# A change to a kernel

A Trainium2 kernel in raw Bass. Each change is traced through the code before it is run; then its result is given, and at the end why.

## The inputs

The reference program's inputs, by name, type and shape:

~~~text
x: float32 [100000, 128]
src: int32 [50000]
dst: int32 [50000]
edge_attr_10: float32 [50000, 10]
edge_weight: float32 [50000]
L0_gnn_W1_l: float32 [128, 128]
L0_gnn_b1_l: float32 [128]
L0_gnn_W1_r: float32 [128, 128]
L0_gnn_W2_l: float32 [128, 128]
L0_gnn_b2_l: float32 [128]
L0_gnn_W2_r: float32 [128, 128]
L1_gnn_Wl: float32 [4, 128, 128]
L1_gnn_Wr: float32 [4, 128, 128]
L1_gnn_b: float32 [4, 128]
L2_gnn_W0: float32 [128, 128]
L2_gnn_b0: float32 [128]
L2_gnn_W1: float32 [128, 128]
L2_gnn_b1: float32 [128]
L2_gnn_att: float32 [4, 32]
L2_gnn_scale: float32 [128]
L2_gnn_offset: float32 [128]
L3_gnn_Wq: float32 [128, 128]
L3_gnn_bq: float32 [128]
L3_gnn_Wk: float32 [128, 128]
L3_gnn_bk: float32 [128]
L3_gnn_Wv: float32 [128, 128]
L3_gnn_bv: float32 [128]
L3_gnn_We: float32 [128, 10]
L3_gnn_Wskip: float32 [128, 128]
L3_gnn_bskip: float32 [128]
L3_gnn_gamma: float32 [128]
L3_gnn_beta: float32 [128]
~~~

## The kernel

This version passes the check below. Parts that the changes do not touch are left out, as marked.

~~~python
from contextlib import ExitStack
import concourse.bass as bass
from concourse import mybir
F32 = mybir.dt.float32
I32 = mybir.dt.int32
U8 = mybir.dt.uint8
BF16 = mybir.dt.bfloat16
F16 = mybir.dt.float16
ALU = mybir.AluOpType
ACT = mybir.ActivationFunctionType
AX_X = mybir.AxisListType.X
P = 128
RPP = 4
GROUP = P * RPP
UNIT = 2 * GROUP
CPB = 4
BLOCK = P * CPB
BIG = 1e30
LN_EPS = 1e-5
LOW_BITS = 9
DIGITS = 1 << LOW_BITS
# ... lines 22 to 34 stand in the diff
    E = io["src"].shape[0]
    D = io["x"].shape[1]
    EDIM = io["edge_attr_10"].shape[1]
    HEADS, HDIM = io["L2_gnn_att"].shape
    assert D == P and HEADS * HDIM == D
    Stage.every = []
    UNITS = N // UNIT
    TAILP = (N - UNITS * UNIT - GROUP) // RPP
    assert UNITS * UNIT + GROUP + TAILP * RPP == N and 0 < TAILP <= P
    BLOCKS = -(-E // BLOCK)
# ... lines 45 to 48 left out
    RESTE = E - FULLB * BLOCK
    assert FULLB == BLOCKS - 1 and 1 < RESTE < BLOCK
    NOWHERE = 1 << 17
    assert N <= NOWHERE and NOWHERE >> LOW_BITS < DIGITS
# ... lines 53 to 59 stand in the diff
    v1 = [io["L1_gnn_Wr"][k] for k in range(4)]
    c1 = [io["L1_gnn_b"][k:k + 1, :] for k in range(4)]
    def row(v):
        return v.unsqueeze(0)
    ROUNDS = [
        (SAGE, "norm", x_in, None, node_a, io["L0_gnn_W1_l"], io["L0_gnn_W1_r"], row(io["L0_gnn_b1_l"])),
        (SAGE, "norm_ln", node_a, x_in, node_x, io["L0_gnn_W2_l"], io["L0_gnn_W2_r"], row(io["L0_gnn_b2_l"])),
        (SAGE, "relu", node_x, None, node_a, w1[0], v1[0], c1[0]),
        (SAGE, "relu", node_a, None, node_b, w1[1], v1[1], c1[1]),
        (SAGE, "relu", node_b, None, node_a, w1[2], v1[2], c1[2]),
        (SAGE, "relu_ln", node_a, node_x, node_b, w1[3], v1[3], c1[3]),
# ... lines 71 to 73 left out
    NR = len(ROUNDS)
# ... lines 75 to 79 left out
    all_dense = list(range(NR))
    all_store = list(range(NR + 1))
    tails = {k: [r for r in range(NR) if ROUNDS[r][1] == k] for k in ("norm", "norm_ln", "relu", "relu_ln", "gat", "tr")}
    norm_rounds = tails["norm"] + tails["norm_ln"]
# ... lines 84 to 89 stand in the diff
        def sb2(name, shape, dt=F32):
            return [sb(f"{name}{k}", shape, dt) for k in range(2)]
        def sem(name):
# ... lines 93 to 102 stand in the diff
        attr_dram = nc.dram_tensor("attr_dram", [EPAD, EDIM], F32).ap()
        ident = sb("ident", [P, P])
        score_ones = sb("score_ones", [P, P])
        head_mask = sb("head_mask", [P, P])
# ... lines 107 to 125 left out
        scale_bc, offset_bc = sb("scale_bc", [P, P]), sb("offset_bc", [P, P])
# ... lines 127 to 177 left out
        attr_t = sb2("attr_t", [EDIM, BLOCK])
        wt_bc = sb2("wt_bc", [P, BLOCK])
        start_neg = sb2("start_neg", [P, BLOCK + 1])
        logit_raw = sb2("logit_raw", [P, BLOCK])
        logit = sb2("logit", [P, BLOCK])
        gdst_t = prod = logit
        full_max = sb2("full_max", [P, BLOCK])
        msg = full_max
        expd = sb2("expd", [P, BLOCK])
        carry = sb2("carry", [P, 4])
# ... lines 188 to 194 stand in the diff
        small = sb("small", [P, 6, 2 * RPP])
        small2 = sb("small2", [P, 6, 2 * RPP])
        spark = sb("spark", [1, 2])
        st6, mv = sb("st6", [P, 2 * RPP, 6]), sb("mv", [P, 2 * RPP, 2])
        pe_bank = [ctx.enter_context(nc.psum_tensor(f"edge_bank{k}", [P, BLOCK], F32)) for k in range(4)]
        ht_bank = [ctx.enter_context(nc.psum_tensor(f"ht_bank{k}", [P, GROUP], F32)) for k in range(2)]
        o_bank = [ctx.enter_context(nc.psum_tensor(f"o_bank{k}", [P, GROUP], F32)) for k in range(2)]
        filled, loaded, prep, prep_pe, prep_act, prep_pool = (sem(n) for n in ("filled", "loaded", "prep", "prep_pe", "prep_act", "prep_pool"))
        zeroed, keep_out, keep_in, padded, tables_done = (sem(n) for n in ("zeroed", "keep_out", "keep_in", "padded", "tables_done"))
        key_ready = sem("key_ready")
        ends_in = sem("ends_in")
        keep_ready = sem("keep_ready")
        att_ready = sem("att_ready")
        last_start, first_start = sem("last_start"), sem("first_start")
        last_start_t, first_start_t = sem("last_start_t"), sem("first_start_t")
        tab_ready, tab_t = sem("tab_ready"), sem("tab_t")
        tab_used = sem("tab_used")
        sort_ready, sort_t, sort_used = sem("sort_ready"), sem("sort_t"), sem("sort_used")
        hot = sem("hot")
        counted = [sem(f"counted{k}") for k in range(CPB)]
        ranked, placed = sem("ranked"), sem("placed")
        slot_ready = [sem(f"slot_ready{q}") for q in range(2)]
        rec_out = [sem(f"rec_out{q}") for q in range(2)]
        rec_in = sem("rec_in")
        bn_var, bn_coef = sem("bn_var"), sem("bn_coef")
        pool_turn, sp_turn, dve_turn = sem("pool_turn"), sem("sp_turn"), sem("dve_turn")
        gidx_ready = Stage([sem(f"gidx_ready{q}") for q in range(2)], all_edges, PAIRS + 1)
# ... lines 222 to 247 left out
        mm_ready = unit_stage("mm_ready", all_store)
        sum_ready = unit_stage("sum_ready", all_dense)
        sq_ready = unit_stage("sq_ready", norm_rounds)
        ss_ready = unit_stage("ss_ready", norm_rounds)
        nrm_ready = both_stage("nrm_ready", norm_rounds)
        t1_ready = unit_stage("t1_ready", t1_rounds)
        t2_ready = unit_stage("t2_ready", ln_rounds)
        var_ready = both_stage("var_ready", ln_rounds)
        sd_ready = both_stage("sd_ready", ln_rounds)
        gvar_ready = both_stage("gvar_ready", tails["gat"])
# ... lines 258 to 266 stand in the diff
        scale_step = sem("scale_step")
        edge_steps = sem("edge_steps")
        unit_steps = sem("unit_steps")
        class Steps:
            def __init__(self, dve, semaphore, base, count, iteration, per=None):
                per = count if per is None else per
                self.dve, self.sem, self.value, self.n, self.count = dve, semaphore, base + iteration * per, 0, count
            def mark(self, instruction):
                instruction.then_inc(self.sem, 1)
                self.n += 1
            def wait(self):
                self.dve.wait_ge(self.sem, self.value + self.n)
            def done(self, instruction):
                self.mark(instruction)
                self.wait()
            def end(self):
# ... lines 283 to 288 stand in the diff
                p = width(u, s)
                return t[first:first + p * RPP].rearrange("(p j) f -> p (j f)", j=RPP)
            return unit_rows(t)[bass.ds(u, 1), s].rearrange("o p f -> (o p) f")
        def width(u, s):
            return TAILP if isinstance(u, int) and u == UNITS and s == 1 else P
        def flat(t, p=P):
            return t[0:p].rearrange("p j f -> p (j f)")
        def bc_rows(t, p):
            return t[0:p].unsqueeze(1).to_broadcast([p, RPP, P])
# ... lines 298 to 339 left out
        def _(sp):
            sp.wait_ge(filled, FILLS)
            dst, src = io["dst"], io["src"]
            def load(to, of):
                sp.dma_start(to, of).then_inc(loaded, 16)
# ... lines 345 to 391 left out
            for r in range(NR):
                kind, tail, h_of, res_of, _, _, _, _ = ROUNDS[r]
                if r > 0:
                    for s in range(2):
                        sp.wait_ge(stored[s], stored.at(r, 0))
                        sp.sem_inc(sp_turn, 1)
# ... lines 398 to 406 left out
                def load_weights(i, q, r=r):
                    sp.wait_ge(sums_ready[q], sums_ready.at(r, i))
                    sp.sem_inc(sp_turn, 1)
                    sp.dma_start(wt_bc[q][:], weight_v[bass.ds(i, 1), q].to_broadcast([P, BLOCK])).then_inc(extra_in[q], 16)
                def load_attr(i, r=r):
                    for q in range(2):
                        sp.wait_ge(at_ready[q], at_ready.at(r, i))
                        sp.sem_inc(sp_turn, 1)
                        sp.dma_start(attr[q][:], attr_v[bass.ds(i, 1), q].rearrange("o p k f -> (o p) k f")).then_inc(extra_in[q], 16)
                def before_units(i, r=r):
                    for q in range(2):
                        sp.wait_ge(scattered[q], scattered.at(r, i))
                    sp.sem_inc(sp_turn, 1)
                def load_h(u, r=r, h_of=h_of):
                    for s in range(2):
                        sp.wait_ge(htp_ready[s], htp_ready.at(r, u))
                        sp.sem_inc(sp_turn, 1)
                        sp.dma_start(flat(h_in[s], width(u, s)), group_dram(h_of, u, s)).then_inc(h_loaded[s], 16)
                def unit(u, r=r, res_of=res_of):
                    for s in range(2):
                        sp.wait_ge(sum_ready[s], sum_ready.at(r, u))
                        sp.sem_inc(sp_turn, 1)
                        sp.dma_start(flat(agg_in[s], width(u, s)), group_dram(agg[order(r)], u, s)).then_inc(agg_loaded[s], 16)
                    if res_of is not None:
                        for s in range(2):
                            sp.wait_ge(t2_ready[s], t2_ready.at(r, u))
                            sp.sem_inc(sp_turn, 1)
                            sp.dma_start(flat(res_in[s], width(u, s)), group_dram(res_of, u, s)).then_inc(res_loaded[s], 16)
# ... lines 435 to 444 left out
            for s in range(2):
                sp.wait_ge(stored[s], stored.at(r, 0))
                sp.sem_inc(sp_turn, 1)
            def out_unit(u, turn):
                for s in range(2):
                    sp.wait_ge(t2_ready[s], t2_ready.at(r, u))
                    sp.sem_inc(sp_turn, 1)
                    sp.dma_start(flat(agg_in[s], width(u, s)), group_dram(node_x, u, s)).then_inc(agg_loaded[s], 16)
# ... lines 453 to 458 left out
        def _(pool):
# ... lines 460 to 471 left out
            for n in range(2):
                with pool.Fori(0, PAIRS) as i:
                    for q in range(2):
                        pool.wait_ge(slot_ready[q], n * PAIRS + i + 2)
                        pool.sem_inc(pool_turn, 1)
# ... lines 477 to 481 left out
            for r in range(NR):
                kind, _, h_of, _, _, _, _, _ = ROUNDS[r]
                if r > 0:
                    for s in range(2):
                        pool.wait_ge(stored[s], stored.at(r, 0))
                def gathers(q, r=r, kind=kind, h_of=h_of):
                    for k in range(CPB):
                        pool.indirect_dma_start(gath[q][:, k, :], None, h_of,
                                                bass.IndirectOffsetOnAxis(g_idx[q][:, k:k + 1], 0)).then_inc(gathered[q], 16)
# ... lines 491 to 537 left out
        def _(pe):
# ... lines 539 to 548 left out
            def transposed(tables, semaphore):
                for t, bank in tables:
                    for k in range(CPB):
                        last = pe.transpose(bank[:, k * BLOCKS:(k + 1) * BLOCKS], t[:, k * P:(k + 1) * P],
# ... lines 553 to 558 left out
            for t in range(2):
# ... lines 560 to 565 left out
                for n in range(2):
# ... lines 567 to 574 left out
                    for m in range(2):
                        for first in range(0, width_n, P):
                            last = min(first + P, width_n)
# ... lines 578 to 612 left out
            for r in range(NR):
                kind, tail = ROUNDS[r][0:2]
                def sage_pair(i, r=r):
                    for q in range(2):
                        pe.wait_ge(gathered[q], gathered.at(r, i + 1))
                        pe.wait_ge(run_ready[q], run_ready.at(r, i))
                        for k in range(CPB):
                            last = pe.transpose(pe_bank[q][:, k * P:(k + 1) * P], gath[q][:, k, :], ident[:])
                        last.then_inc(gt_ready[q], 1)
                    for q in range(2):
                        pe.wait_ge(run_ready[q], run_ready.at(r, i + 1))
                        pe.wait_ge(y_ready[q], y_ready.at(r, i))
                        for k in range(CPB):
                            last = pe.matmul(pe_bank[2 + q][:, k * P:(k + 1) * P], run[q][:, k * P:(k + 1) * P],
                                             w_l[r][:], start=True, stop=True, skip_group_check=True)
                        last.then_inc(yp_ready[q], 1)
                def rows_out(i, q, r):
# ... lines 630 to 632 left out
                    for k in range(CPB):
                        last = pe.matmul(pe_bank[2 + q][:, k * HEADS:(k + 1) * HEADS], den[q][:, k * P:(k + 1) * P],
                                         head_pick[:], start=True, stop=True, skip_group_check=True)
                    last.then_inc(yp_ready[q], 1)
                def gat_front(i, q, r=r):
                    pe.wait_ge(gathered[q], gathered.at(r, i + 1))
                    pe.wait_ge(y_ready[q], y_ready.at(r, i))
                    for k in range(CPB):
                        last = pe.transpose(pe_bank[q][:, k * P:(k + 1) * P], gath[q][:, k, :], ident[:])
                    last.then_inc(gt_ready[q], 1)
# ... lines 643 to 645 left out
                def tr_front(i, q, r=r):
# ... lines 647 to 651 left out
                    for k in range(CPB):
                        last = pe.transpose(pe_bank[2 + q][:, k * P:(k + 1) * P], gath_d[q][:, k, :], ident[:])
                    last.then_inc(gt_ready[q], 1)
                    pe.wait_ge(extra_in[q], extra_in.at(r, i + 1))
                    pe.wait_ge(gts_ready[q], gts_ready.at(r, i + 1))
                    for k in range(CPB):
                        last = pe.transpose(pe_bank[q][0:EDIM, k * P:(k + 1) * P], attr[q][:, k, :], ident[:])
                    last.then_inc(at_ready[q], 1)
# ... lines 660 to 686 left out
                def front(u, r=r, tail=tail):
                    for s in range(2):
# ... lines 689 to 693 left out
                        for j in range(RPP):
                            last = pe.transpose(ht_bank[s][:, j * P:j * P + p], h_in[s][0:p, j, :], ident[0:p, 0:p])
                        last.then_inc(htp_ready[s], 1)
                    for s in range(2):
# ... lines 698 to 702 left out
                        for j in range(RPP):
                            last = pe.matmul(o_bank[s][0:p, j * P:(j + 1) * P], h_t[s][:, j, 0:p], w_r[r][:],
                                             start=False, stop=j == RPP - 1, skip_group_check=True)
                        last.then_inc(mm_ready[s], 1)
                def unit(u, r=r, tail=tail):
                    if not isinstance(u, int) or u + 1 <= UNITS:
                        front(u + 1)
                    if tail == "tr":
                        for s in range(2):
                            p = width(u, s)
                            pe.wait_ge(out_ready[s], out_ready.at(r, u + 1))
                            if not isinstance(u, int) or u + 1 <= UNITS:
                                pe.wait_ge(ht_ready[s], ht_ready.at(r, u + 2))
                            for j in range(RPP):
                                last = pe.transpose(ht_bank[s][:, j * P:j * P + p], h_out[s][0:p, j, :], ident[0:p, 0:p])
                            last.then_inc(hot_ready[s], 1)
# ... lines 719 to 728 left out
            def out_front(u):
                for s in range(2):
# ... lines 731 to 733 left out
                    for j in range(RPP):
                        last = pe.transpose(ht_bank[s][:, j * P:j * P + p], h_in[s][0:p, j, :], ident[0:p, 0:p])
                    last.then_inc(htp_ready[s], 1)
                for s in range(2):
                    p = width(u, s)
                    pe.wait_ge(ht_ready[s], ht_ready.at(r, u + 1))
                    pe.wait_ge(t2_ready[s], t2_ready.at(r, u))
                    for j in range(RPP):
                        last = pe.transpose(o_bank[s][0:p, j * P:(j + 1) * P], h_t[s][:, j, 0:p], ident[:])
                    last.then_inc(mm_ready[s], 1)
# ... lines 744 to 747 left out
        def _(act):
# ... lines 749 to 752 left out
            for to, bank, col in ([(w0_t, pe_bank[0], 0), (w_r[R_GAT], pe_bank[0], P), (wq_t, pe_bank[1], 0),
                                                 (wk_t, pe_bank[1], P), (wv_t, pe_bank[2], 0), (w_r[R_TR], pe_bank[2], P)]):
                act.wait_ge(prep_pe, 7)
                act.activation(to[:], bank[:, col:col + P], ACT.Copy).then_inc(prep_act, 1)
            act.activation(we_t[:], pe_bank[3][0:EDIM, 0:P], ACT.Copy).then_inc(prep_act, 1)
            act.wait_ge(prep_pe, 8)
            act.activation(w_att[:], o_bank[0][:, 0:P], ACT.Copy).then_inc(prep_act, 1)
            act.activation(cols[:, C_BATT:C_BATT + 1], o_bank[0][:, P:P + 1], ACT.Copy).then_inc(prep_act, 1)
# ... lines 761 to 766 stand in the diff
                        act.wait_ge(yp_ready[q], yp_ready.at(r, i + 1))
                        act.wait_ge(scattered[q], scattered.at(r, i))
                        for k in range(CPB):
                            last = act.activation(y_rows[q][:, k, :], pe_bank[2 + q][:, k * P:(k + 1) * P], ACT.Copy,
                                                  scale=inv[:, bass.ds(2 * i + q, 1), k])
                        last.then_inc(y_ready[q], 1)
                def start_marks(i, q, r):
                    act.wait_ge(shift_ready[q], shift_ready.at(r, i))
                    act.activation(start_neg[q][:, 0:BLOCK], keep[:, bass.ds((2 * i + q) * BLOCK, BLOCK)], ACT.Copy,
                                   scale=BIG, bias=-BIG).then_inc(neg_ready[q], 1)
# ... lines 777 to 780 left out
                def gat_front(i, q, r=r):
# ... lines 782 to 786 left out
                    act.activation(logit_raw[q][:], pe_bank[q][:], ACT.Identity,
                                   bias=cols[:, C_BATT:C_BATT + 1]).then_inc(raw_ready[q], 1)
# ... lines 789 to 794 left out
                def tr_keys(i, q, r=r):
# ... lines 796 to 799 left out
                    act.activation(logit_raw[q][:], pe_bank[q][:], ACT.Identity,
                                   bias=cols[:, C_BK:C_BK + 1]).then_inc(raw_ready[q], 1)
# ... lines 802 to 823 left out
                def store(u, s, r, h_to):
                    act.wait_ge(out_ready[s], out_ready.at(r, u + 1))
                    act.dma_start(group_dram(h_to, u, s), flat(h_out[s], width(u, s))).then_inc(stored[s], 16)
# ... lines 827 to 833 left out
                def unit(u, r=r, tail=tail, h_to=h_to):
# ... lines 835 to 837 left out
                    if tail in ("norm", "norm_ln"):
                        for s in range(2):
                            p = width(u, s)
                            act.wait_ge(sum_ready[s], sum_ready.at(r, u + 1))
                            act.activation(sq[s][0:p], total[s][0:p], ACT.Square).then_inc(sq_ready[s], 1)
                            if tail == "norm_ln":
                                act.activation(t1[s][0:p], total[s][0:p], ACT.Relu).then_inc(t1_ready[s], 1)
                    if tail in ("relu", "tr"):
                        for s in range(2):
                            p = width(u, s)
                            act.wait_ge(sum_ready[s], sum_ready.at(r, u + 1))
                            act.wait_ge(stored[s], stored.at(r, u))
                            if tail == "tr":
                                act.wait_ge(hot_ready[s], hot_ready.at(r, u))
                            act.activation(h_out[s][0:p], total[s][0:p], ACT.Relu).then_inc(out_ready[s], 1)
                    if tail == "gat":
                        for s in range(2):
                            p = width(u, s)
                            act.wait_ge(sum_ready[s], sum_ready.at(r, u + 1))
# ... lines 857 to 866 stand in the diff
                        for s in range(2):
                            p = width(u, s)
# ... lines 869 to 884 stand in the diff
                def normalised(u, s, r, of=t2, turn=0):
                    p = width(u, s)
                    act.wait_ge(rs_ready[0], rs_ready.at(r, u + 1))
                    act.wait_ge(stored[s], stored.at(r, u))
                    for j in range(RPP):
                        last = act.activation(h_out[s][0:p, j, :], of[s][0:p, j, :], ACT.Identity,
                                              scale=small2[0:p, 2 + 2 * turn, s * RPP + j:s * RPP + j + 1],
                                              bias=small2[0:p, 3 + 2 * turn, s * RPP + j:s * RPP + j + 1])
                    last.then_inc(out_ready[s], 1)
                def fetch(function, before):
                    act.wait_ge(fetched, before + 1)
# ... lines 896 to 902 left out
                if kind == GAT:
                    for q in range(2):
                        gat_front(0, q)
# ... lines 906 to 911 stand in the diff
            act.wait_ge(bn_coef, 1)
            def out_front(u):
                for s in range(2):
                    p = width(u, s)
                    act.wait_ge(htp_ready[s], htp_ready.at(r, u + 1))
                    act.wait_ge(mm_ready[s], mm_ready.at(r, u))
                    act.activation(h_t[s][:, :, 0:p], ht_bank[s][:].rearrange("p (j n) -> p j n", j=RPP)[:, :, 0:p],
                                   ACT.Identity, scale=bn_work[:, 4:5], bias=bn_work[:, 5:6]).then_inc(ht_ready[s], 1)
            def finished(u, turn):
# ... lines 921 to 933 left out
            for s in range(2):
                act.wait_ge(stored[s], stored.at(r, UNITS + 1))
        @block.vector
        def _(dve):
# ... lines 938 to 944 left out
            def done(instruction):
                instruction.then_inc(prep, 1)
                n[0] += 1
                dve.wait_ge(prep, n[0])
# ... lines 949 to 955 left out
                dve.memset(idx[q][:, BLOCKS:BLOCKS + 2, :], 0)
            dve.memset(before_f[:], float(NW + 1))
            dve.memset(after_f[:], float(NW))
# ... lines 959 to 964 stand in the diff
            done(dve.memset(carry_row[:], 0.0))
            dve.wait_ge(loaded, 16 * len(LOADS))
            done(dve.tensor_scalar(att_rep[:], head_mask[:], cols[:, C_ATT:C_ATT + 1], None, ALU.mult))
            dve.sem_inc(att_ready, 1)
            dve.wait_ge(prep_pool, 8)
            for part in range(3):
                done(dve.tensor_copy(b_low[:], b_rep[:]))
                done(dve.tensor_copy(b_wide[:], b_low[:]))
                if part == 0:
                    done(dve.tensor_scalar(b_parts[:], b_wide[:], ident[0:3, 0:1], None, ALU.mult))
# ... lines 975 to 983 left out
            def build_tables(t):
                dve.sem_inc(key_ready, 1)
# ... lines 986 to 991 left out
                dve.sem_inc(keep_ready, 1)
# ... lines 993 to 997 left out
                if t == 0:
# ... lines 999 to 1001 left out
                    dve.sem_inc(last_start, 1)
# ... lines 1003 to 1005 left out
                    dve.sem_inc(first_start, 1)
# ... lines 1007 to 1012 left out
                dve.sem_inc(tab_ready, 1)
# ... lines 1014 to 1023 left out
                dve.sem_inc(tab_used, 1)
            build_tables(0)
            for semaphore in (*counted, placed, *slot_ready):
                dve.sem_inc(semaphore, 1)
            for n_pass in range(2):
# ... lines 1029 to 1035 left out
                dve.sem_inc(sort_ready, 1)
# ... lines 1037 to 1040 left out
                dve.sem_inc(sort_used, 1)
# ... lines 1042 to 1053 left out
                def place_pair(i, final):
                    for q in range(2):
                        b = 2 * i + q
                        for k in range(CPB):
# ... lines 1058 to 1062 left out
                            dve.tensor_tensor_reduce(picked[:, 0:width_n], onehot[k][:, 0:width_n], pe_bank[2 + k % 2][:, 0:width_n],
                                                     1.0, 0.0, ALU.mult, ALU.add, place_f[:, k:k + 1]).then_inc(placed, 1)
# ... lines 1065 to 1084 left out
            for stage in Stage.every:
                for semaphore in stage.sems:
                    if stage.step == 1:
                        dve.sem_inc(semaphore, 1)
            dve.sem_inc(fetched, 1)
            dve.sem_inc(edge_steps, 1)
            dve.sem_inc(unit_steps, 1)
            dve.sem_inc(tables_done, 1)
            esteps, usteps = 1, 1
# ... lines 1094 to 1100 stand in the diff
                    dve.tensor_copy(g_idx[q][:], idx[order(r)][:, q, 0:2 * CPB]).then_inc(gidx_ready[q], 1)
                def next_gather(i, q, r):
                    dve.wait_ge(gathered[q], gathered.at(r, i + 1))
                    if ROUNDS[r][0] == TR:
                        dve.wait_ge(gathered_d[q], gathered_d.at(r, i + 1))
                    dve.tensor_copy(g_idx[q][:], idx[order(r)][:, bass.ds(2 * i + 2 + q, 1), 0:2 * CPB].rearrange("p o k -> p (o k)")
                                    ).then_inc(gidx_ready[q], 1)
                def next_scatter(i, q, r):
                    dve.wait_ge(scattered[q], scattered.at(r, i))
                    dve.tensor_copy(s_idx[q][:], idx[order(r)][:, bass.ds(2 * i + q, 1), 2 * CPB:3 * CPB].rearrange("p o k -> p (o k)")
# ... lines 1111 to 1113 left out
                def sage_pair(i, r=r):
                    for q in range(2):
# ... lines 1116 to 1119 left out
                        dve.tensor_tensor_scan(run[q][:], keep_of(i, q), pe_bank[q][:], run[1 - q][:, BLOCK - 1:BLOCK],
                                               ALU.mult, ALU.add).then_inc(run_ready[q], 1)
                        next_scatter(i, q, r)
                def maxima(i, q, r, st, logits):
                    before = 1 - q
# ... lines 1125 to 1133 left out
                def sums(i, q, r, st, values, bias_col, weighted_by):
                    before = 1 - q
# ... lines 1136 to 1148 left out
                    dve.tensor_tensor_scan(num[q][:], keep_of(i, q), msg[q][:], carry[q][:, 3:4], ALU.mult,
                                           ALU.add).then_inc(sums_ready[q], 1)
                def divided_rows(i, q, r, st):
# ... lines 1152 to 1155 left out
                    dve.tensor_tensor(y_rows[q][:].rearrange("p k (h d) -> p (k h) d", h=HEADS),
                                      pe_bank[q][:].rearrange("p (n d) -> p n d", d=HDIM),
                                      den_inv[q][:, 1].unsqueeze(2).to_broadcast([P, CPB * HEADS, HDIM]),
                                      ALU.mult).then_inc(y_ready[q], 1)
# ... lines 1160 to 1190 left out
                def tr_product(i, q, r=r):
                    dve.wait_ge(raw_ready[q], raw_ready.at(r, i + 1))
                    dve.scalar_tensor_tensor(prod[q][:], pe_bank[2 + q][:], cols[:, C_BQ:C_BQ + 1], logit_raw[q][:],
                                             ALU.add, ALU.mult).then_inc(prod_ready[q], 1)
# ... lines 1195 to 1204 left out
                def tr_pair(i, r=r, base=esteps, per=eper):
# ... lines 1206 to 1212 left out
                    if not (isinstance(i, int) and i == PAIRS - 1):
                        tr_product(i + 1, 0)
                    rows_done(i, 1, st)
                    st.end()
                def statistics(st, u, of, ready):
# ... lines 1218 to 1225 stand in the diff
                        p = width(u, s)
# ... lines 1227 to 1241 stand in the diff
                    for s in range(2):
                        p = width(u, s)
                        dve.wait_ge(mm_ready[s], mm_ready.at(r, u + 1))
                        dve.wait_ge(agg_loaded[s], agg_loaded.at(r, u + 1))
# ... lines 1246 to 1251 stand in the diff
                            dve.wait_ge(sq_ready[s], sq_ready.at(r, u + 1))
                            dve.tensor_reduce(small[0:p, 0, s * RPP:(s + 1) * RPP], sq[s][0:p], AX_X, ALU.add).then_inc(ss_ready[s], 1)
                        dve.wait_ge(nrm_ready[0], nrm_ready.at(r, u + 1))
                        st.done(dve.tensor_scalar(small[:, 2, :], small[:, 1, :], 1e-12, None, ALU.max))
                        st.done(dve.reciprocal(small[:, 5, :], small[:, 2, :]))
                        for s in range(2):
                            p = width(u, s)
                            if tail == "norm":
                                dve.wait_ge(stored[s], stored.at(r, u))
                                for j in range(RPP):
                                    last = dve.tensor_scalar(h_out[s][0:p, j, :], total[s][0:p, j, :], small[0:p, 5, s * RPP + j:s * RPP + j + 1],
                                                             0.0, ALU.mult, ALU.max)
                                last.then_inc(out_ready[s], 1)
                            else:
                                dve.wait_ge(t1_ready[s], t1_ready.at(r, u + 1))
# ... lines 1267 to 1273 stand in the diff
                        for s in range(2):
                            p = width(u, s)
# ... lines 1276 to 1287 stand in the diff
                        dve.scalar_tensor_tensor(small2[:, 0, :], mv[:, :, 0], -1.0, small[:, 2, :],
                                                 ALU.mult, ALU.mult).then_inc(grs_ready[0], 1)
                        for s in range(2):
                            p = width(u, s)
                            dve.wait_ge(res_loaded[s], res_loaded.at(r, u + 1))
                            st.mark(dve.tensor_tensor(res_in[s][0:p], res_in[s][0:p], bc_rows(offset_bc, p), ALU.add))
# ... lines 1294 to 1303 stand in the diff
                            g = 2 * u + s
                            dve.wait_ge(hot_ready[s], hot_ready.at(r, u + 1))
                            place = bn_stat[:, g, :] if isinstance(u, int) else bn_stat[:, bass.ds(g, 1), :].rearrange("p o c -> p (o c)")
                            dve.bn_stats(place, ht_bank[s][:].rearrange("p (j n) -> p j n", j=RPP)[:, :, 0:p]).then_inc(bn_ready[s], 1)
                    st.end()
                if kind == GAT:
                    gat_first()
# ... lines 1311 to 1316 stand in the diff
                dve.wait_ge(bn_ready[s], bn_ready.at(R_TR, UNITS + 1))
            done(dve.bn_aggr(bn_work[:, 0:2], bn_stat[:].rearrange("p g c -> p (g c)")))
            done(dve.tensor_scalar(bn_work[:, 2:3], bn_work[:, 1:2], 1e-5, None, ALU.add))
            dve.sem_inc(bn_var, 1)
            dve.wait_ge(prep_act, 10)
            done(dve.reciprocal(bn_work[:, 6:7], bn_work[:, 3:4]))
            done(dve.tensor_tensor(bn_work[:, 4:5], cols[:, C_GAMMA:C_GAMMA + 1], bn_work[:, 6:7], ALU.mult))
            done(dve.tensor_tensor(bn_work[:, 7:8], bn_work[:, 0:1], bn_work[:, 4:5], ALU.mult))
            done(dve.tensor_tensor(bn_work[:, 5:6], cols[:, C_BETA:C_BETA + 1], bn_work[:, 7:8], ALU.subtract))
            dve.sem_inc(bn_coef, 1)
            r = R_OUT
            oper = 2
            def out_scales(u, turn):
                scale = small2[:, 2 + 2 * turn, :]
                dve.wait_ge(sd_ready[0], sd_ready.at(r, u + 1))
                dve.reciprocal(scale, small[:, 4, :]).then_inc(scale_step, 1)
                dve.wait_ge(scale_step, u + 1)
                dve.scalar_tensor_tensor(small2[:, 3 + 2 * turn, :], mv[:, :, 0], -1.0, scale, ALU.mult, ALU.mult
                                         ).then_inc(rs_ready[0], 1)
            def out_unit(u, turn):
                st = Steps(dve, unit_steps, usteps, oper, u)
                of = (t2, total)[turn]
                for s in range(2):
                    p = width(u, s)
                    dve.wait_ge(mm_ready[s], mm_ready.at(r, u + 1))
                    dve.wait_ge(agg_loaded[s], agg_loaded.at(r, u + 1))
                    dve.wait_ge(out_ready[s], out_ready.at(r, u - 1))
                    dve.tensor_tensor(flat(of[s], p), o_bank[s][0:p, :], flat(agg_in[s], p), ALU.add).then_inc(t2_ready[s], 1)
                if not isinstance(u, int) or u > 0:
                    out_scales(u - 1, 1 - turn)
                def ready(s):
# ... lines 1348 to 1354 stand in the diff
            out_scales(UNITS, UNITS % 2)
_INS = ["x", "src", "dst", "edge_attr_10", "edge_weight", "L0_gnn_W1_l", "L0_gnn_b1_l", "L0_gnn_W1_r", "L0_gnn_W2_l",
        "L0_gnn_b2_l", "L0_gnn_W2_r", "L1_gnn_Wl", "L1_gnn_Wr", "L1_gnn_b", "L2_gnn_W0", "L2_gnn_b0", "L2_gnn_W1",
        "L2_gnn_b1", "L2_gnn_att", "L2_gnn_scale", "L2_gnn_offset", "L3_gnn_Wq", "L3_gnn_bq", "L3_gnn_Wk", "L3_gnn_bk",
        "L3_gnn_Wv", "L3_gnn_bv", "L3_gnn_We", "L3_gnn_Wskip", "L3_gnn_bskip", "L3_gnn_gamma", "L3_gnn_beta"]
def kernel(**inputs):
# ... lines 1361 to 1365 left out
    for name in _INS:
        a = _np.ascontiguousarray(inputs[name])
        arrays[f"in_{name}_dram"] = a
        io[name] = nc.dram_tensor(f"in_{name}_dram", a.shape, mybir.dt.from_np(a.dtype), kind="ExternalInput").ap()
# ... lines 1370 to 1373 left out
~~~

## The check

Each version is built for the chip and then run in the instruction-level simulator with its race detector on. The run must end, and the outputs must be finite and agree with the reference within bounds. A version can fail by a data race, a semaphore race, a deadlock, NaN or inf, wrong values, a read of memory that it has not written, or a refusal by the build. The simulator fills memory that was never written with NaN and refuses most reads of bytes that still belong to an earlier tile. The race detector takes semaphore waits and drains, with what follows from them, as order. Queue order serves between TensorE's matmuls and transposes, except in the row-tile case below; on another engine it does not order a compute instruction's write after an earlier compute instruction's read, whatever the distance. It also counts as data races, when nothing orders them, two engines on one PSUM bank and 32-partition quadrant, reads included; two matmuls from different row tiles of one tiling mode into one bank and quadrant; and two Pool instructions in which different Q7 cores both read or both write the same 16 partitions, the cores being counted from each operand's start partition. A wait on an engine's compute instruction covers its earlier compute instructions. Most reads of SBUF or PSUM bytes last written under another tensor's name are refused, padding included.

## Change 1, to the kernel above

~~~diff
--- before.py
+++ after.py
@@ -22,13 +22,13 @@
 REC = 4
 class Stage:
     every = []
-    def __init__(self, sems, rounds, per_round, step=1):
-        self.sems, self.rounds, self.per_round, self.step = sems, rounds, per_round, step
+    def __init__(self, sems, rounds, per_round, step=1, longer=()):
+        self.sems, self.rounds, self.per_round, self.step, self.longer = sems, rounds, per_round, step, longer
         Stage.every.append(self)
     def __getitem__(self, slot):
         return self.sems[slot]
     def at(self, r, n):
-        before = len([x for x in self.rounds if x < r]) * self.per_round
+        before = len([x for x in self.rounds if x < r]) * self.per_round + len([x for x in self.longer if x < r])
         return (n + before) * self.step + (self.step == 1)
 def gnn_kernel(nc, io, out):
     N = io["x"].shape[0]
@@ -53,7 +53,11 @@
     WIDTHS = [DIGITS, (NOWHERE >> LOW_BITS) + 8]
     SHIFT = UNIT.bit_length() - 1
     SAGE, GAT, TR = "sage", "gat", "tr"
-    dram = {n: nc.dram_tensor(n, [N, D], F32).ap() for n in ("node_a", "node_b", "node_x", "agg0", "agg1")}
+    SLOTS = 128
+    assert UNITS + 1 < SLOTS
+    roomy = {n: nc.dram_tensor(n, [SLOTS * UNIT, D], F32).ap() for n in ("node_a", "node_b", "node_x")}
+    dram = {n: roomy[n][0:N] for n in roomy}
+    dram.update({n: nc.dram_tensor(n, [N, D], F32).ap() for n in ("agg0", "agg1")})
     x_in, node_a, node_b, node_x = io["x"], dram["node_a"], dram["node_b"], dram["node_x"]
     agg = [dram["agg0"], dram["agg1"]]
     w1 = [io["L1_gnn_Wl"][k] for k in range(4)]
@@ -84,6 +88,8 @@
     t1_rounds = tails["norm_ln"] + tails["gat"]
     ln_rounds = sorted(tails["norm_ln"] + tails["relu_ln"] + tails["gat"] + [R_OUT])
     res_rounds = sorted(tails["norm_ln"] + tails["relu_ln"] + tails["gat"])
+    BEHIND = ("norm_ln", "relu_ln", "gat")
+    behind_rounds = sorted(r for k in BEHIND for r in tails[k])
     with ExitStack() as ctx:
         def sb(name, shape, dt=F32):
             return ctx.enter_context(nc.sbuf_tensor(name, shape, dt))
@@ -93,10 +99,10 @@
             return ctx.enter_context(nc.semaphore(name))
         def edge_stage(name, rounds, step=1):
             return Stage([sem(f"{name}{k}") for k in range(2)], rounds, PAIRS, step)
-        def both_stage(name, rounds):
-            return Stage([sem(name)], rounds, UNITS + 1)
-        def unit_stage(name, rounds, step=1):
-            return Stage([sem(f"{name}{k}") for k in range(2)], rounds, UNITS + 1, step)
+        def both_stage(name, rounds, longer=()):
+            return Stage([sem(name)], rounds, UNITS + 1, 1, longer)
+        def unit_stage(name, rounds, step=1, longer=()):
+            return Stage([sem(f"{name}{k}") for k in range(2)], rounds, UNITS + 1, step, longer)
         keep_dram = [nc.dram_tensor(f"keep_dram{t}", [EPAD], U8).ap() for t in range(2)]
         weight_dram = nc.dram_tensor("weight_dram", [EPAD], F32).ap()
         rec_dram = [nc.dram_tensor(f"rec_dram{t}", [EPAD, REC], F32).ap() for t in range(2)]
@@ -188,7 +194,8 @@
         den_inv = sb2("den_inv", [P, 2, CPB * HEADS])
         h_in, agg_in, res_in = sb2("h_in", [P, RPP, P]), sb2("agg_in", [P, RPP, P]), sb2("res_in", [P, RPP, P])
         h_t = sb2("h_t", [P, RPP, P])
-        total, t2 = sb2("total", [P, RPP, P]), sb2("t2", [P, RPP, P])
+        total, t2_both = sb2("total", [P, RPP, P]), sb2("t2", [P, 2, RPP, P])
+        t2 = [t[:, 0] for t in t2_both]
         t1, sq = ([zeros[:, (2 * n + k) * GROUP:(2 * n + k + 1) * GROUP].rearrange("p (j f) -> p j f", j=RPP)
                    for k in range(2)] for n in range(2))
         h_out = sb2("h_out", [P, RPP, P])
@@ -258,9 +265,10 @@
         gsd_ready = both_stage("gsd_ready", tails["gat"])
         grs_ready = both_stage("grs_ready", tails["gat"])
         gln_ready = unit_stage("gln_ready", tails["gat"])
-        rs_ready = both_stage("rs_ready", ln_rounds)
-        out_ready = unit_stage("out_ready", all_store)
-        stored = unit_stage("stored", all_store, 16)
+        rs_ready = both_stage("rs_ready", ln_rounds, behind_rounds)
+        rcp_ready = both_stage("rcp_ready", behind_rounds, behind_rounds)
+        out_ready = unit_stage("out_ready", all_store, 1, behind_rounds)
+        stored = unit_stage("stored", all_store, 16, behind_rounds)
         hot_ready = unit_stage("hot_ready", [R_TR])
         bn_ready = unit_stage("bn_ready", [R_TR])
         fetched = sem("fetched")
@@ -283,6 +291,15 @@
                 assert self.n == self.count
         def unit_rows(t):
             return t[0:UNITS * UNIT].rearrange("(u h p j) f -> u h p (j f)", h=2, p=P, j=RPP)
+        def t2_at(s, p, u, j=None):
+            if isinstance(u, int):
+                t = t2_both[s][0:p, u & 1]
+            else:
+                t = t2_both[s][0:p, bass.ds(u & 1, 1)].rearrange("p o j f -> p (o j) f")
+            return t if j is None else t[:, j, :]
+        def slot_dram(t, u, s):
+            every = t.rearrange("(u h p j) f -> u h p (j f)", h=2, p=P, j=RPP)
+            return every[bass.ds((u + (SLOTS - 1)) & (SLOTS - 1), 1), s].rearrange("o p f -> (o p) f")
         def group_dram(t, u, s):
             if isinstance(u, int):
                 first = u * UNIT + s * GROUP
@@ -761,6 +778,7 @@
             act.wait_ge(tables_done, 1)
             for r in range(NR):
                 kind, tail, _, _, h_to, _, _, _ = ROUNDS[r]
+                h_to_roomy = roomy[{0: "node_a", 1: "node_x", 5: "node_b", 6: "node_x"}.get(r, "node_a")]
                 act.wait_ge(keep_in, 16 * len([x for x in keep_loads if x <= r]))
                 def sage_pair(i, r=r):
                     for q in range(2):
@@ -857,10 +875,14 @@
                             act.activation(t1[s][0:p], total[s][0:p], ACT.Relu).then_inc(t1_ready[s], 1)
                     if ahead and tail == "gat":
                         front(u + 1)
+                    if tail in BEHIND:
+                        finish(u, 0)
                     if tail in ("norm", "norm_ln"):
                         for s in range(2):
                             act.wait_ge(ss_ready[s], ss_ready.at(r, u + 1))
                         act.activation(small[:, 1, :], small[:, 0, :], ACT.Sqrt).then_inc(nrm_ready[0], 1)
+                    if tail in ("norm_ln", "relu_ln"):
+                        finish(u, 1)
                     if tail == "gat":
                         act.wait_ge(gvar_ready[0], gvar_ready.at(r, u + 1))
                         act.activation(small[:, 1, :], small[:, 0, :], ACT.Sqrt).then_inc(gsd_ready[0], 1)
@@ -869,16 +891,28 @@
                             act.wait_ge(grs_ready[0], grs_ready.at(r, u + 1))
                             act.wait_ge(out_ready[s], out_ready.at(r, u))
                             for j in range(RPP):
-                                last = act.activation(t2[s][0:p, j, :], t1[s][0:p, j, :], ACT.Identity,
+                                last = act.activation(t2_at(s, p, u, j), t1[s][0:p, j, :], ACT.Identity,
                                                       scale=small[0:p, 2, s * RPP + j:s * RPP + j + 1],
                                                       bias=small2[0:p, 0, s * RPP + j:s * RPP + j + 1])
                             last.then_inc(gln_ready[s], 1)
-                    if tail in ("norm_ln", "relu_ln", "gat"):
+                        finish(u, 1)
+                    if tail in BEHIND:
                         roots(u, r)
-                        for s in range(2):
-                            normalised(u, s, r)
+                        return
                     for s in range(2):
                         store(u, s, r, h_to)
+                def finish(e, s, r=r, h_to=h_to, h_to_roomy=h_to_roomy):
+                    p = width(e - 1, s) if isinstance(e, int) else P
+                    act.wait_ge(rs_ready[0], rs_ready.at(r, e + 1))
+                    act.wait_ge(stored[s], stored.at(r, e))
+                    for j in range(RPP):
+                        last = act.activation(h_out[s][0:p, j, :], t2_at(s, p, e + 1, j), ACT.Identity,
+                                              scale=small2[0:p, 2, s * RPP + j:s * RPP + j + 1],
+                                              bias=small2[0:p, 3, s * RPP + j:s * RPP + j + 1])
+                    last.then_inc(out_ready[s], 1)
+                    act.wait_ge(out_ready[s], out_ready.at(r, e + 1))
+                    to = group_dram(h_to, e - 1, s) if isinstance(e, int) else slot_dram(h_to_roomy, e, s)
+                    act.dma_start(to, flat(h_out[s], p)).then_inc(stored[s], 16)
                 def roots(u, r):
                     act.wait_ge(var_ready[0], var_ready.at(r, u + 1))
                     act.activation(small[:, 4, :], small[:, 3, :], ACT.Sqrt).then_inc(sd_ready[0], 1)
@@ -906,6 +940,9 @@
                     exponentials(0, 0, r)
                 front(0)
                 schedule(act, r, {SAGE: sage_pair, GAT: gat_pair, TR: tr_pair}[kind], lambda i: None, unit)
+                if tail in BEHIND:
+                    for s in range(2):
+                        finish(UNITS + 1, s)
             act.wait_ge(bn_var, 1)
             act.activation(bn_work[:, 3:4], bn_work[:, 2:3], ACT.Sqrt).then_inc(prep_act, 1)
             r = R_OUT
@@ -959,6 +996,8 @@
             dve.memset(all_ones[:], 1.0)
             dve.memset(no_ones[:], 0.0)
             dve.memset(spark[:], 0.0)
+            for t in (*t2_both, small, small2, mv):
+                dve.memset(t[:], 1.0)
             dve.memset(carry[0][:], 0.0)
             dve.memset(carry[1][:], 0.0)
             dve.memset(rec_t[:], 0.0)
@@ -1094,7 +1133,7 @@
             for r in range(NR):
                 kind, tail = ROUNDS[r][0:2]
                 eper = {SAGE: 0, GAT: 2 * 8, TR: 2 * 6}[kind]
-                uper = {"norm": 2, "norm_ln": 5, "relu": 0, "relu_ln": 3, "gat": 3 + 4 + 3, "tr": 0}[tail]
+                uper = {"norm": 2, "norm_ln": 4, "relu": 0, "relu_ln": 2, "gat": 3 + 4 + 2, "tr": 0}[tail]
                 dve.wait_ge(keep_in, 16 * len([x for x in keep_loads if x <= r]))
                 for q in range(2):
                     dve.wait_ge(gathered[q], gathered.at(r, 0))
@@ -1218,8 +1257,9 @@
                     for s in range(2):
                         p = width(u, s)
                         ready(s)
+                        dve.sem_inc(dve_turn, 1)
                         for j in range(RPP):
-                            last = dve.bn_stats(st6[0:p, s * RPP + j, :], of[s][0:p, j, :])
+                            last = dve.bn_stats(st6[0:p, s * RPP + j, :], of(s, p, j))
                     st.done(last)
                     dve.sem_inc(dve_turn, 1)
                     for s in range(2):
@@ -1227,15 +1267,20 @@
                         for j in range(RPP):
                             last = dve.bn_aggr(mv[0:p, s * RPP + j, :], st6[0:p, s * RPP + j, :])
                     st.done(last)
-                def layer_norm(st, u, r, of=t2, turn=0):
+                def second_statistics(st, u, r):
                     def ready(s):
                         dve.wait_ge(t2_ready[s], t2_ready.at(r, u + 1))
-                    statistics(st, u, of, ready)
+                        if s == 0:
+                            dve.wait_ge(rs_ready[0], rs_ready.at(r, u + 1))
+                    statistics(st, u, lambda s, p, j: t2_at(s, p, u, j), ready)
                     dve.tensor_scalar(small[:, 3, :], mv[:, :, 1], LN_EPS, None, ALU.add).then_inc(var_ready[0], 1)
-                    scale = small2[:, 2 + 2 * turn, :]
-                    dve.wait_ge(sd_ready[0], sd_ready.at(r, u + 1))
-                    st.done(dve.reciprocal(scale, small[:, 4, :]))
-                    dve.scalar_tensor_tensor(small2[:, 3 + 2 * turn, :], mv[:, :, 0], -1.0, scale,
+                def scales(e, r=r):
+                    dve.wait_ge(sd_ready[0], sd_ready.at(r, e))
+                    for s in range(2):
+                        dve.wait_ge(out_ready[s], out_ready.at(r, e))
+                    dve.reciprocal(small2[:, 2, :], small[:, 4, :]).then_inc(rcp_ready[0], 1)
+                    dve.wait_ge(rcp_ready[0], rcp_ready.at(r, e + 1))
+                    dve.scalar_tensor_tensor(small2[:, 3, :], mv[:, :, 0], -1.0, small2[:, 2, :],
                                              ALU.mult, ALU.mult).then_inc(rs_ready[0], 1)
                 def unit(u, r=r, tail=tail, base=usteps, per=uper):
                     st = Steps(dve, unit_steps, base, per, u)
@@ -1246,6 +1291,8 @@
                         if r not in ln_rounds:
                             dve.wait_ge(out_ready[s], out_ready.at(r, u))
                         dve.tensor_tensor(flat(total[s], p), o_bank[s][0:p, :], flat(agg_in[s], p), ALU.add).then_inc(sum_ready[s], 1)
+                    if tail in BEHIND:
+                        scales(u)
                     if tail in ("norm", "norm_ln"):
                         for s in range(2):
                             p = width(u, s)
@@ -1267,7 +1314,7 @@
                                 dve.wait_ge(res_loaded[s], res_loaded.at(r, u + 1))
                                 dve.wait_ge(out_ready[s], out_ready.at(r, u))
                                 for j in range(RPP):
-                                    last = dve.scalar_tensor_tensor(t2[s][0:p, j, :], t1[s][0:p, j, :], small[0:p, 5, s * RPP + j:s * RPP + j + 1],
+                                    last = dve.scalar_tensor_tensor(t2_at(s, p, u, j), t1[s][0:p, j, :], small[0:p, 5, s * RPP + j:s * RPP + j + 1],
                                                                     res_in[s][0:p, j, :], ALU.mult, ALU.add)
                                 last.then_inc(t2_ready[s], 1)
                     if tail == "relu_ln":
@@ -1276,12 +1323,12 @@
                             dve.wait_ge(res_loaded[s], res_loaded.at(r, u + 1))
                             dve.wait_ge(sum_ready[s], sum_ready.at(r, u + 1))
                             dve.wait_ge(out_ready[s], out_ready.at(r, u))
-                            dve.scalar_tensor_tensor(flat(t2[s], p), flat(total[s], p), 0.0, flat(res_in[s], p), ALU.max,
+                            dve.scalar_tensor_tensor(t2_at(s, p, u), total[s][0:p], 0.0, res_in[s][0:p], ALU.max,
                                                      ALU.add).then_inc(t2_ready[s], 1)
                     if tail == "gat":
                         def ready(s):
                             dve.wait_ge(t1_ready[s], t1_ready.at(r, u + 1))
-                        statistics(st, u, t1, ready)
+                        statistics(st, u, lambda s, p, j: t1[s][0:p, j, :], ready)
                         dve.tensor_scalar(small[:, 0, :], mv[:, :, 1], 1e-9, None, ALU.add).then_inc(gvar_ready[0], 1)
                         dve.wait_ge(gsd_ready[0], gsd_ready.at(r, u + 1))
                         st.done(dve.reciprocal(small[:, 2, :], small[:, 1, :]))
@@ -1294,10 +1341,10 @@
                         for s in range(2):
                             p = width(u, s)
                             dve.wait_ge(gln_ready[s], gln_ready.at(r, u + 1))
-                            st.done(dve.tensor_tensor(t2[s][0:p], t2[s][0:p], bc_rows(scale_bc, p), ALU.mult))
-                            dve.tensor_tensor(t2[s][0:p], t2[s][0:p], res_in[s][0:p], ALU.add).then_inc(t2_ready[s], 1)
-                    if tail in ("norm_ln", "relu_ln", "gat"):
-                        layer_norm(st, u, r)
+                            st.done(dve.tensor_tensor(t2_at(s, p, u), t2_at(s, p, u), bc_rows(scale_bc, p), ALU.mult))
+                            dve.tensor_tensor(t2_at(s, p, u), t2_at(s, p, u), res_in[s][0:p], ALU.add).then_inc(t2_ready[s], 1)
+                    if tail in BEHIND:
+                        second_statistics(st, u, r)
                     if tail == "tr":
                         for s in range(2):
                             p = width(u, s)
@@ -1311,6 +1358,8 @@
                 if kind == TR:
                     tr_first()
                 schedule(dve, r, {SAGE: sage_pair, GAT: gat_pair, TR: tr_pair}[kind], lambda i: None, unit)
+                if tail in BEHIND:
+                    scales(UNITS + 1)
                 esteps += eper * PAIRS
                 usteps += uper * (UNITS + 1)
             for s in range(2):
@@ -1348,7 +1397,7 @@
                     dve.wait_ge(t2_ready[s], t2_ready.at(r, u + 1))
                     if s == 0 and (not isinstance(u, int) or u > 0):
                         dve.wait_ge(rs_ready[0], rs_ready.at(r, u))
-                statistics(st, u, of, ready)
+                statistics(st, u, lambda s, p, j: of[s][0:p, j, :], ready)
                 dve.tensor_scalar(small[:, 3, :], mv[:, :, 1], LN_EPS, None, ALU.add).then_inc(var_ready[0], 1)
                 st.end()
             out_units(dve, out_unit)
~~~

### Trace

1. The diff, in order.
 - `Stage` gains `longer`, one extra count per listed earlier round.
 - `node_a`, `node_b` and `node_x` become 128-slot tensors, viewed as `[0:N]`.
 - `BEHIND` names norm_ln, relu_ln and gat; the stage helpers pass `longer` through.
 - `t2` doubles to `t2_both` `[P, 2, RPP, P]`; old `t2` is slot 0.
 - `rs_ready`, `out_ready` and `stored` become longer; `rcp_ready` is new.
 - `t2_at` and `slot_dram` are new index helpers.
 - ACT normalises and stores unit e-1 in `finish(e, s)`, with a last `finish(UNITS + 1, s)`.
 - DVE gets memsets, new `uper` counts, `second_statistics`, `scales`, one extra `dve_turn` increment and a callable `of`.
 - The relu_ln and gat operands use `t2_at`; `scales(UNITS + 1)` closes a round, and the output unit passes a lambda.

2. Counts. In a behind round `scales` runs for 0..UNITS and once more, so `rs_ready` and `rcp_ready` gain UNITS+2. `finish` likewise gives UNITS+2 to `out_ready` and 16·(UNITS+2) to `stored`. `at` adds UNITS+1 per earlier round plus one per longer round. For round 1 at n=0 `rs_ready` waits 1, supplied by the initial `dve.sem_inc(semaphore, 1)`; for round 5 it waits (UNITS+1)+1+1, which round 1 has reached. `stored` has step 16 and no initial one. R_OUT adds only its normal count and is not in `behind_rounds`. All agree.

3. Step counters. norm_ln has two `st.done` for maximum and reciprocal and two in statistics: 4. relu_ln has 2. gat has 2+1, then two marks and two dones, then 2: 9 = 3+4+2. `scales` marks none. The assertion in `end` holds for these.

4. First trip, round 1, u=0. Does anything read unwritten bytes? `scales(0)` reads `small[:, 4, :]` and `mv`, both memset to 1. It writes 1 and -1 into `small2` rows 2 and 3. `finish(0, s)` reads `t2_at(s, p, 1, j)`, slot 1, also memset to 1; the output is 0. `done(dve.memset(carry_row[:], 0.0))` follows these memsets, so its wait covers them, and ACT rounds start after `tables_done`. In rounds 5 and 6 the same places hold finite earlier values. Closed.

5. Where does this dummy store land? With a loop value u=0, `(u + (SLOTS - 1)) & (SLOTS - 1)` is 127, rows 130048 upward. `UNITS + 1 < SLOTS` keeps node rows below slot 127, since the tail belongs to slot UNITS ≤ 126. u=1 gives slot 0 and u=5 gives slot 4, rows 4096 + s·512, equal to `unit_rows`. u=UNITS as an int uses `group_dram(h_to, UNITS-1, s)`. The last finish uses UNITS with `width` TAILP for s=1. An int 0 would give a negative row slice; `schedule` is left out, so this is not decided, but `isinstance(u, int)` and the dynamic forms fit a loop with an int tail.

6. Is `h_to_roomy` the right tensor? Round 1 goes by `ROUNDS` to `node_x`, and 5 to `node_b`. Both match. Round 6 is in omitted lines; the later residual load from `node_x` is consistent with the map.

7. t2 slots. Unit u is written in slot u&1. `finish(e)` reads (e+1)&1, the slot of e-1. The writer at u needs the reader of u-2, which is `finish(u-1)`. Its increment makes `out_ready.at(r, u)`, and that is waited on before the norm_ln and relu_ln writes and before ACT's gat writes. For u=2: `finish(1)` read slot 0, count 3 is awaited, slot 0 is overwritten. gat's in-place DVE product waits `gln_ready`, and the next in-place operation follows `st.done`.

8. Can scales be overwritten while ACT reads them? `scales(e)` awaits `out_ready[s].at(r, e)` for both s, hence both parts of `finish(e-1)`. `finish(e)` awaits `rs_ready.at(r, e + 1)`. The reciprocal result is awaited through `rcp_ready` before it is read. Row 0 of `small2`, which gat uses, is disjoint from rows 2 and 3.

9. Does `mv` survive until `scales(u)`? It runs before any statistics of unit u, so it holds unit u-1. In gat the first statistics rewrite `mv` without a direct `rs_ready` wait. The race rule gives no queue order to a DVE write after a read. However `st.done(last)` on the `bn_stats`, issued after the scale instruction, stands before `bn_aggr`, and a wait covers earlier instructions. `second_statistics` also waits on `rs_ready.at(r, u + 1)`. Its `st6` write follows the preceding `bn_aggr` wait. That closes the same-engine hazards, which the Trainium skill's VectorE page warns a DRAIN does not close for read-after-write.

10. `small[:, 4, :]` is read by `scales(u)`; `roots(u)` writes it after `var_ready.at(r, u + 1)`, incremented behind the `rs_ready` wait. Row 3 is rewritten after `sd_ready.at(r, u)`, so ACT has read it. Ordered both ways.

11. Removed waits of `normalised`. norm_ln rewrites `sq` and `t1` after `sum_ready.at(r, u + 1)`, whose DVE instruction follows the previous unit's reads and thus covers them. In gat, `roots(u-1)` waited on `var_ready`, which follows DVE's `gln_ready` waits, covering ACT's own reads of `t1`. `total` in relu_ln is rewritten after statistics waits issued after its read. `res_in` is reloaded after `t2_ready`, as its last use requires.

12. `h_out`: `finish(e)` awaits `stored.at(r, e)`, the e earlier stores, then awaits its activation before the DMA. The DMA page of the Trainium skill says only the full 16 means landed; there is one store in flight per s-semaphore, so no count can be filled by another. The next round's `stored.at(r, 0)` includes the extra store, so gathers see the final tail.

13. A cycle? At unit u, DVE sums, then `scales(u)` needs `roots(u-1)` and `finish(u-1)`, both issued in ACT's previous unit. ACT emits `sq` and `t1` before `finish(u, 0)`, so DVE's later waits are served. `finish(u, 1)` needs nothing newer than `scales(u)`. `roots(u)` then needs DVE statistics, which need no further finish. At the end `scales(UNITS + 1)` needs `finish(UNITS)`, already issued, and the last finishes follow. In gat, front and `finish(u, 0)` precede `gvar_ready`; DVE does not need them between its `t1_ready` wait and its `gvar_ready` increment. No cycle.

14. Operands. `t2_at` gives `[p, 4, 128]` for int and loop values, matching `total[s][0:p]` and `res_in[s][0:p]`; with `j` it gives `[p, 128]`. All are SBUF fp32 on ACT or DVE, starting at partition 0. Added SBUF is 2·2048 = 4096 bytes per partition; the total cannot be formed. `u & 1` on a loop value is a builder expression whose handling the printed lines do not show.

15. The riskiest new access is the DVE or ACT write into the reused t2 slot against delayed `finish` reads; `out_ready.at(r, u)` closes it. Small doubts remain over space, register expressions and the omitted schedule. The forecast is a pass.

Verdict before the run: it passes the check (chance of passing: 80 in 100).

### Result

The version passed the check. It also gave the right result on a Trainium2 chip.

## Why change 1 passed

A near version produced NaN or inf:

~~~text
NonfiniteError: small2 has 1024 nonfinite elements, 100%
~~~

From that version to this one:

~~~diff
--- before.py
+++ after.py
@@ -998,5 +998,5 @@
             dve.memset(spark[:], 0.0)
             for t in (*t2_both, small, small2, mv):
-                dve.memset(t[:], 0.0)
+                dve.memset(t[:], 1.0)
             dve.memset(carry[0][:], 0.0)
             dve.memset(carry[1][:], 0.0)
@@ -1258,4 +1258,5 @@
                         p = width(u, s)
                         ready(s)
+                        dve.sem_inc(dve_turn, 1)
                         for j in range(RPP):
                             last = dve.bn_stats(st6[0:p, s * RPP + j, :], of(s, p, j))
~~~

The pipeline now starts each `BEHIND` round with an empty unit. `scales(0)` runs before `second_statistics` has produced anything for that round, and computes `dve.reciprocal(small2[:, 2, :], small[:, 4, :])`. In round 1, the first such round, no earlier round has written row 4 of `small`: the only earlier round has tail `norm`, which uses rows 0, 1, 2 and 5. The operand is therefore the setup value.

`dve.memset(t[:], 1.0)` makes it 1. The reciprocal is 1, the following `scalar_tensor_tensor` gives -1 from `mv`, and `finish(0, s)` turns slot 1 of `t2_both` into finite zeros. Loop units send this dummy result to slot 127 through `slot_dram`, above the node rows.

The near version wrote 0.0 there. Row 4 was initialised, yet its reciprocal is infinite. Row 2 of `small2` has 128 × 8 = 1024 elements, which matches `small2 has 1024 nonfinite elements, 100%`; the reciprocal that wrote it is thus the likely source. The code's arithmetic and the finiteness check decide this: a discarded warm-up value that later arithmetic reads must still be finite. In rounds 5 and 6 row 4 holds square roots from earlier rounds. The chip result for the near version is not run.

The trace in hindsight. The forecast was right. Step 4 decided it: it traced `small[:, 4, :]` and `mv` to memsets of 1 and obtained 1 and -1. It asked only about unwritten bytes, though, while the real hazard was an initialised zero in a reciprocal. Step 7 is false in "count 3 is awaited": in round 1 `out_ready.at(r, 2)` is 2 + (UNITS + 1) + 1 = UNITS + 4, since round 0 counts too. Steps 5 and 6 rested on left-out lines, the `schedule` helper and the entry of round 6. The passing run settles those doubts for the tested shapes, together with the SBUF space and the building of `u & 1` in step 14.

To carry over. When a software pipeline gains an empty first trip, follow its initial values through each reciprocal or root: memory that is written but holds zero can still make a discarded result infinite.
